# A change to a kernel

A Trainium2 kernel in Tile for eight cores. Each change is traced through the code before it is run; then its result is given, and at the end why.

## The reference

~~~python
import numpy as np
import jax
import jax.numpy as jnp
def _softmax(x, axis=-1):
    return jax.nn.softmax(x, axis=axis)
def _gelu(x):
    return jax.nn.gelu(x, approximate=True)
def _silu(x):
    return jax.nn.silu(x)
def _sigmoid(x):
    return jax.nn.sigmoid(x)
def _layernorm(x, axis=-1, eps=1e-05):
    m = jnp.mean(x, axis=axis, keepdims=True)
    v = jnp.var(x, axis=axis, keepdims=True)
    return (x - m) / jnp.sqrt(v + eps)
def _scatter_add(tgt, idx, src, axis=0):
    return tgt.at[idx].add(src)
def _segment_sum(src, seg, n):
    return jax.ops.segment_sum(src, seg, n)
kernel_name = 'mk_seq_postln_d1_jaxref_r8_cc7ee3'
def setup_float32(seed: int=0):
    np.random.seed(seed)
    _w = jnp.asarray
    def _L0_attn_setup():
        import jax, jax.numpy as jnp
        import numpy as np
        EMBED_DIM = 128
        NUM_HEADS = 16
        HEAD_DIM = EMBED_DIM // NUM_HEADS
        WL_CHANNELS = 16
        BATCH = 1
        SEQ = 128
        KERR = 2.7e-18 * 1000000.0
        SCALE = 1.0 / np.sqrt(HEAD_DIM)
        W_INIT = 0.02
        key = jax.random.key(0)
        ks = jax.random.split(key, 7)
        x = jax.random.normal(ks[0], (BATCH, SEQ, EMBED_DIM), dtype=jnp.float32)
        Wq = jax.random.normal(ks[1], (EMBED_DIM, EMBED_DIM), dtype=jnp.float32) * W_INIT
        Wk = jax.random.normal(ks[2], (EMBED_DIM, EMBED_DIM), dtype=jnp.float32) * W_INIT
        Wv = jax.random.normal(ks[3], (EMBED_DIM, EMBED_DIM), dtype=jnp.float32) * W_INIT
        Wo = jax.random.normal(ks[4], (EMBED_DIM, EMBED_DIM), dtype=jnp.float32) * W_INIT
        bq = jnp.zeros((EMBED_DIM,), jnp.float32)
        bk = jnp.zeros((EMBED_DIM,), jnp.float32)
        bv = jnp.zeros((EMBED_DIM,), jnp.float32)
        bo = jnp.zeros((EMBED_DIM,), jnp.float32)
        phase_modulators = jax.random.normal(ks[5], (WL_CHANNELS, NUM_HEADS), dtype=jnp.float32)
        interference_weights = jnp.ones((WL_CHANNELS,), jnp.float32)
        return {'x': x, 'Wq': Wq, 'bq': bq, 'Wk': Wk, 'bk': bk, 'Wv': Wv, 'bv': bv, 'Wo': Wo, 'bo': bo, 'phase_modulators': phase_modulators, 'interference_weights': interference_weights}
    _L0_attn_in = _L0_attn_setup()
    def _L0_ffn_setup():
        import jax, jax.numpy as jnp
        import numpy as np
        TOP_K = 2
        key = jax.random.key(0)
        ks = jax.random.split(key, 5)
        B, T, D, F, E = (2, 256, 128, 512, 8)
        x = jax.random.normal(ks[0], (B, T, D), dtype=jnp.float32)
        router_w = jax.random.normal(ks[1], (D, E + 1), dtype=jnp.float32) * 0.02
        router_b = jax.random.normal(ks[2], (E + 1,), dtype=jnp.float32) * 0.02
        w1 = jax.random.normal(ks[3], (E, D, F), dtype=jnp.float32) * 0.02
        w2 = jax.random.normal(ks[4], (E, F, D), dtype=jnp.float32) * 0.02
        return {'x': x, 'router_w': router_w, 'router_b': router_b, 'w1': w1, 'w2': w2}
    _L0_ffn_in = _L0_ffn_setup()
    _d = {'L0_attn_x': _L0_attn_in['x'], 'L0_attn_Wq': _L0_attn_in['Wq'], 'L0_attn_bq': _L0_attn_in['bq'], 'L0_attn_Wk': _L0_attn_in['Wk'], 'L0_attn_bk': _L0_attn_in['bk'], 'L0_attn_Wv': _L0_attn_in['Wv'], 'L0_attn_bv': _L0_attn_in['bv'], 'L0_attn_Wo': _L0_attn_in['Wo'], 'L0_attn_bo': _L0_attn_in['bo'], 'L0_attn_phase_modulators': _L0_attn_in['phase_modulators'], 'L0_attn_interference_weights': _L0_attn_in['interference_weights'], 'L0_ffn_router_w': _L0_ffn_in['router_w'], 'L0_ffn_router_b': _L0_ffn_in['router_b'], 'L0_ffn_w1': _L0_ffn_in['w1'], 'L0_ffn_w2': _L0_ffn_in['w2']}
    _x0 = _d['L0_attn_x']
    _d['L0_attn_x'] = jax.random.normal(jax.random.fold_in(jax.random.key(0), 1), (4, 1024, 128), dtype=_x0.dtype)
    del _x0
    return _d
def reference_float32(L0_attn_x, L0_attn_Wq, L0_attn_bq, L0_attn_Wk, L0_attn_bk, L0_attn_Wv, L0_attn_bv, L0_attn_Wo, L0_attn_bo, L0_attn_phase_modulators, L0_attn_interference_weights, L0_ffn_router_w, L0_ffn_router_b, L0_ffn_w1, L0_ffn_w2):
    def _L0_attn_ref(x, Wq, bq, Wk, bk, Wv, bv, Wo, bo, phase_modulators, interference_weights):
        import jax, jax.numpy as jnp
        import numpy as np
        EMBED_DIM = 128
        NUM_HEADS = 16
        HEAD_DIM = EMBED_DIM // NUM_HEADS
        WL_CHANNELS = 16
        BATCH = 1
        SEQ = 128
        KERR = 2.7e-18 * 1000000.0
        SCALE = 1.0 / np.sqrt(HEAD_DIM)
        W_INIT = 0.02
        B, S, E = x.shape
        H, D = (NUM_HEADS, HEAD_DIM)
        def proj(W, b):
            y = jnp.einsum('bse,ef->bsf', x, W) + b
            return y.reshape(B, S, H, D).transpose(0, 2, 1, 3)
        Q = proj(Wq, bq)
        K = proj(Wk, bk)
        V = proj(Wv, bv)
        cos_pm = jnp.cos(phase_modulators)
        def wl_step(acc, wl):
            cpm, iw = wl
            m = cpm[None, :, None, None]
            Qw = Q * m
            Kw = K * m
            scores = jnp.einsum('bhqd,bhkd->bhqk', Qw, Kw) * SCALE
            scores = scores * jnp.cos(KERR * scores * scores)
            attn = jax.nn.softmax(scores, axis=-1)
            out = jnp.einsum('bhqk,bhkd->bhqd', attn, V)
            return (acc + out * iw, None)
        acc0 = jnp.zeros((B, H, S, D), x.dtype)
        acc, _ = jax.lax.scan(wl_step, acc0, (cos_pm, interference_weights))
        combined = acc / WL_CHANNELS
        combined = combined.transpose(0, 2, 1, 3).reshape(B, S, E)
        return jnp.einsum('bse,ef->bsf', combined, Wo) + bo
    def _L0_ffn_ref(x, router_w, router_b, w1, w2):
        import jax, jax.numpy as jnp
        import numpy as np
        TOP_K = 2
        E = w1.shape[0]
        logits = x @ router_w + router_b
        probs = jax.nn.softmax(logits, axis=-1)
        top_v, top_i = jax.lax.top_k(probs, TOP_K)
        gates = jnp.sum(jax.nn.one_hot(top_i, E + 1, dtype=x.dtype) * top_v[..., None], axis=-2)
        h = jax.nn.gelu(jnp.einsum('btd,edf->ebtf', x, w1), approximate=False)
        y = jnp.einsum('ebtf,efd->ebtd', h, w2)
        out = jnp.einsum('bte,ebtd->btd', gates[..., :E], y) + gates[..., E:] * x
        return out
    x = L0_attn_x
    x = _layernorm(x + _L0_attn_ref(x, L0_attn_Wq, L0_attn_bq, L0_attn_Wk, L0_attn_bk, L0_attn_Wv, L0_attn_bv, L0_attn_Wo, L0_attn_bo, L0_attn_phase_modulators, L0_attn_interference_weights), axis=-1)
    x = _layernorm(x + _L0_ffn_ref(x, L0_ffn_router_w, L0_ffn_router_b, L0_ffn_w1, L0_ffn_w2), axis=-1)
    return x
_drawn_inputs = setup_float32
def setup_float32(seed=0):
    import zlib
    import numpy as np
    out = dict(_drawn_inputs(seed))
    spreads = {'L0_attn_bq': (0.0, 0.8),
     'L0_attn_bk': (0.0, 0.8),
     'L0_attn_bv': (0.0, 0.375),
     'L0_attn_bo': (0.0, 0.1),
     'L0_attn_interference_weights': (1.0, 0.6)}
    factors = {'L0_attn_Wq': 8.0,
     'L0_attn_Wk': 8.0,
     'L0_attn_Wv': 8.0,
     'L0_attn_Wo': 2.925,
     'L0_attn_phase_modulators': 8.0,
     'L0_ffn_router_w': 6.429,
     'L0_ffn_router_b': 8.0,
     'L0_ffn_w1': 5.623,
     'L0_ffn_w2': 5.541}
    for name, (base, spread) in spreads.items():
        noise = np.random.default_rng([zlib.crc32(name.encode()), seed]).standard_normal(out[name].shape)
        drawn = base * np.exp(spread * noise) if base else spread * noise
        out[name] = jnp.asarray(drawn.astype(out[name].dtype))
    for name, factor in factors.items():
        out[name] = (out[name] * factor).astype(out[name].dtype)
    return out
def setup_inputs():
    return {k: jnp.asarray(v).astype(jnp.bfloat16) for k, v in setup_float32(0).items()}
def reference(**inputs):
    out = reference_float32(**{k: v.astype(jnp.float32) for k, v in inputs.items()})
    return jax.tree.map(lambda v: v.astype(jnp.bfloat16), out)
~~~

## The kernel

This version passes the check below. Parts that the changes do not touch are left out, as marked.

~~~python
import math
import ml_dtypes
import numpy as np
from concourse import bass, mybir
N_CORES = 8
H, W, D = 16, 16, 8
E_DIM = 128
SEQ, QN = 1024, 512
KT = SEQ // 128
QC = QN // 128
J = 3
NE, F = 8, 512
EPS = 1e-5
LOG2E = 1.0 / math.log(2.0)
T_SCALE = LOG2E / math.sqrt(D) * 256.0
MAGIC = 12582912.0
TWO_PI = 2.0 * math.pi
TWO_PI_HI = 6.28125
PI_HI = 3.140625
KERR = 2.7e-18 * 1000000.0
LIMIT = (100.0 * 256.0 / T_SCALE) ** 2
VS = 32 * H
BF = mybir.dt.bfloat16
# ... lines 24 to 29 left out
AX = mybir.AxisListType
NT = 2 * H
AHEAD, SKEW, POOL_END, ACT_END, LATE = 1, 4, 3, 2, 0.5
PA_BUFS, UD_BUFS, UP_BUFS, NZ_BUFS, NM_BUFS = 4, 6, 3, 12, 3
# ... lines 34 to 38 left out
def plan():
    STEP, DT, LAT = 0.265, 0.02, 0.25
    chans = [(T, (T + k) % 4, i) for T in range(NT) for i in range(2) for k in range(4)]
    lin = []
    chan_left, mm_left = [8] * NT, [0] * NT
    ops = []
    free = dict(PE=0.0, ACT=0.2, DVE=1.4, POOL=0.0)
    done = {}
    queue = {g: [] for g in range(4)}
    cur = {g: None for g in range(4)}
    bufs = dict(ACT=PA_BUFS, DVE=UD_BUFS, POOL=UP_BUFS)
    owner, sc_free, rel = {}, [0.0, 0.0], []
    score_n, evac_n, full_prev = 0, 0, False
    norm_q, rb_out, wo_q, wo_cnt = [], [], [], 0
    nz_free, nm_free = NZ_BUFS, NM_BUFS
# ... lines 54 to 62 stand in the diff
        else:
            pre["PE"].append((("nrm", n), 0.15, 0.0, ("hi", n), False))
        if k > 6:
            c = k - 7
            pre["PE" if c % 2 else "DVE"].append((("chk", c), 0.5, 0.0, ("chk", c - 1) if c else ("nrm", 11), False))
    nz_done, zc_done, norm_n = 0, 0, 0
    t = 0.0
    def have(key, lat=LAT):
        return key in done and done[key] + lat <= t
    def load(g, dur):
        soon = sum(1.0 if done["tile", k] <= t + dur + 0.3 else LATE for k in queue[g])
        return KT * soon + (KT - cur[g][1] if cur[g] else 0)
    def oldest():
        return min(k[0] for k in chans + lin)
    def pick(on_act, dur):
# ... lines 78 to 83 left out
        cand = [k for k in cand if have(("evac", k[0] // 2, 3), 0.1)]
# ... lines 85 to 87 left out
        T = k[0]
        if k[:3] in chans:
            chans.remove(k[:3])
            chan_left[T] -= 1
            mm_left[T] += KT if on_act else J * KT
# ... lines 93 to 97 left out
    def release_t16(k):
        h = k[0] // 2
        if not any(c[0] // 2 == h for c in chans + lin):
            done["t16", h] = max(free.values())
    def run(eng, dur, op, key=None):
        ops.append((t, len(ops), op))
# ... lines 104 to 106 left out
    while wo_cnt < NT:
# ... lines 108 to 110 left out
        for eng in pre:
            if free[eng] <= t and pre[eng]:
                key, dur, t0, dep, sc = pre[eng][0]
                if t >= t0 and (dep is None or have(dep)):
                    ok = [x for x in sc_free if x <= t] if sc else [0]
                    if ok:
                        if sc:
                            sc_free.remove(ok[0])
                        pre[eng].pop(0)
                        run(eng, dur, key, key)
                        if key[0] == "lo" or (key[0] == "hi" and key[1] >= 9):
                            sc_free.append(t + dur + LAT)
                        if eng == "PE":
# ... lines 124 to 130 stand in the diff
            elif evac_n < 4 * H and have(("score", h, c)):
                run("ACT", 0.905, ("evac", h, c), ("evac", h, c))
                sc_free.append(t + 0.905 + LAT)
                evac_n += 1
            elif bufs["ACT"] and len(chans) > ACT_END:
                k = pick(True, 3.6)
                if k:
                    bufs["ACT"] -= 1
                    owner[k] = "ACT"
                    run("ACT", 3.6, ("aexp", k), ("tile", k))
                    queue[k[1]].append(k)
                    release_t16(k)
        if free["DVE"] <= t:
            a, b = next(g for g in GROUPS if g[0] <= min(zc_done, NT) - 1 < g[1]) if zc_done else (0, 99)
            if zc_done == b and ("recip", a) not in done and have(("zc", b - 1)):
                run("DVE", 2.2 if b - a == 8 else 1.1, ("recip", a), ("recip", a))
                norm_q += list(range(a, b))
            elif rb_out and have(("rb", rb_out[0])) and nm_free:
                T = rb_out.pop(0)
                nm_free -= 1
                nz_free += 1
                run("DVE", 0.67, ("norm", T), ("norm", T))
                sc_free.append(t + 0.67 + LAT)
                wo_q.append(T)
        for eng, dur in (("DVE", 1.2), ("POOL", 3.65)):
            if free[eng] <= t and bufs[eng] and (eng == "DVE" or len(chans) * J + len(lin) > POOL_END):
                k = pick(False, dur)
                if k:
                    bufs[eng] -= 1
                    owner[k] = eng
                    run(eng, dur, ("lexp", k, eng == "POOL"), ("tile", k))
                    queue[k[1]].append(k)
                    release_t16(k)
        if free["PE"] <= t:
# ... lines 165 to 171 stand in the diff
                full_prev = True
            elif zc_done < nz_done and have(("nz", zc_done)) and (zc_done not in [g[0] for g in GROUPS] or zc_done == 0
                                                                 or have(("recip", [g[0] for g in GROUPS if g[1] == zc_done][0]))):
                run("PE", 0.3 if n_chunks(grp(zc_done)) == 2 else 0.6, ("zc", zc_done), ("zc", zc_done))
                zc_done += 1
                full_prev = True
            elif norm_q and sc_ok and have(("recip", grp(norm_q[0])[0])) and (
                    len(rb_out) == 0 and (t - done.get(("norm", norm_q[0] - 1), 0) > 5 or nz_free < 3 or score_n == 4 * H)):
                T = norm_q.pop(0)
                sc_free.remove(sc_ok[0])
                run("PE", 0.3 if n_chunks(grp(T)) == 2 else 0.6, ("rb", T), ("rb", T))
                rb_out.append(T)
                full_prev = True
            elif wo_q and have(("norm", wo_q[0])):
                T = wo_q.pop(0)
                nm_free += 1
                run("PE", 0.4, ("wo", T, wo_cnt == NT - 1))
                wo_cnt += 1
                full_prev = True
            else:
                mms = []
                for g in range(4):
                    if cur[g] is None:
                        ready = sorted((done["tile", k] + LAT, n) for n, k in enumerate(queue[g])
                                       if (k[0] < 2 or have(("nz", k[0] - 2))) and (owner[k] == "ACT" or have(("vscale", k[3]))))
# ... lines 197 to 199 left out
                    if cur[g]:
# ... lines 201 to 203 left out
                        mms.append([k, kt, False, False])
                        if mm_left[T] == 0 and chan_left[T] == 0:
                            done["pv", T] = t + STEP
                        if kt == KT - 1:
                            rel.append((t + STEP + LAT, owner[k]))
# ... lines 209 to 211 left out
                if mms:
                    run("PE", STEP + (0.109 if full_prev else 0.0), ("pv", mms))
# ... lines 214 to 218 left out
    for mm in (mm for _, _, op in ops if op[0] == "pv" for mm in op[1]):
# ... lines 220 to 222 left out
    for mm in ends.values():
        mm[3] = True
    return [op for _, _, op in ops]
def _tables():
    scales = [float(np.float32(2.0 ** (-j / J)).astype(ml_dtypes.bfloat16)) for j in range(J)]
    shifts = [-math.log2(a) for a in scales]
    p = np.arange(128)
    ident = np.eye(128, dtype=np.float32)
    sel = np.zeros((128, 248), np.float32)
    for s in range(8):
        sel[16 * s + 8, 120 + s] = 1.0
    seliw = np.zeros((128, 2, 128), np.float32)
    for par in range(2):
        for s in range(8):
            w = 4 * (2 * par + s % 2) + s // 2
            seliw[w, par, 16 * s:16 * s + 16] = 1.0 / W
    blk = (p[:, None] // 8 == np.arange(16)[None, :]).astype(np.float32)
    tab = np.concatenate([sel, blk, seliw.reshape(128, -1)], 1)
    r = (p % 32) // 8
    masks = np.stack([-(r == 1).astype(np.float32), -(r == 2).astype(np.float32)], 1)
    return scales, shifts, tab.astype(ml_dtypes.bfloat16), masks, ident
def input_shard_spec():
    return {"L0_attn_x": (("core_a", "core_b"), None, None)}
def kernel(tc, ins, outs):
    nc = tc.nc
    scales, shifts, tab_np, masks_np, ident_np = _tables()
    x = ins["L0_attn_x"]
    out = outs[0]
    ident_d = nc.inline_tensor(ident_np.astype(ml_dtypes.bfloat16))
    tab_d = nc.inline_tensor(tab_np)
    mask_d = nc.inline_tensor(masks_np.astype(np.float32))
    identf_d = nc.inline_tensor(ident_np)
    def row(name):
        return ins[name][:].rearrange("(o n) -> o n", o=1)
    half = nc.sync.partition_id() % 2
    with tc.sbuf_pool(name="const", bufs=1) as cp, \
            tc.psum_pool(name="ps", bufs=1) as pp, \
# ... lines 260 to 283 stand in the diff
        nc.sync.dma_start(out=braw[:, 1, :], in_=row("L0_attn_bk"))
# ... lines 285 to 293 stand in the diff
        nc.sync.dma_start(out=rb[:], in_=row("L0_ffn_router_b"))
# ... lines 295 to 313 stand in the diff
        KTt = [cp.tile([128, SEQ], BF, name=f"KT{i}") for i in range(4)]
        projs, his, sqs = {}, {}, {}
        half_pe = nc.tensor.partition_id() % 2
        xq_cols = xkT[:, bass.ds(half_pe * QN, QN)]
        def vblk(j, k0, k1, lo, hi):
            return vst[:, 16 + (j * KT + k0) * VS:16 + (j * KT + k1) * VS].rearrange("p (a m) -> p a m", m=32)[:, :, lo:hi]
        def wblk(n, i):
            return wpad[:, n, 4 * i:4 * i + 4].rearrange("p g r d -> p (g r d)")
        def pad_heads(eng, dst, src, n, h0, h1):
            eng.tensor_copy(dst[:, n, h0:h1], src[:, n, D * h0:D * h1].rearrange("p (h d) -> p h d", d=D).unsqueeze(2).to_broadcast([src.shape[0], h1 - h0, 4, D]))
        def emit_proj(n):
            if n < 9:
                i, m, cc = n // 3 + 1, min(n % 3, 1), max(n % 3 - 1, 0)
                w_ = wblk(m, i)
            else:
                i, m, cc = 0, min(n - 9, 1), max(n - 10, 0)
                w_ = wraw[:, m, :]
# ... lines 331 to 349 stand in the diff
            split_lo(dst, projs[n][:], his[n], m, i)
        warm = cp.tile([128, 1024], BF, name="warm")
        def keep_busy(n, tag, bufs):
            ps = pp.tile([128, 512], F32, name="warmp", tag=tag, bufs=bufs)
            for _ in range(n):
                nc.tensor.matmul(ps[:], lhsT=warm[:, 0:128], rhs=warm[:, bass.ds(half_pe * QN, QN)], start=True, stop=True)
        with tc.manual_schedule(engines=ENGINES):
            nc.vector.memset(warm[:], 0.0)
            keep_busy(4, "zc", 1)
            nc.gpsimd.memset(vst[:, J * KT * VS:], 0.0)
            nc.gpsimd.memset(vst[:, 12 * VS:24 * VS].rearrange("p (a m) -> p a m", m=32)[:, :, 0:16], 0.0)
            pad_heads(nc.gpsimd, wpad, wraw, 0, 0, 4)
            pad_heads(nc.gpsimd, wpad, wraw, 1, 0, 4)
            for j in range(J):
# ... lines 364 to 388 stand in the diff
                (nc.scalar.copy if hv == 0 else nc.vector.tensor_copy)(xkT[:, 512 * hv:512 * hv + 512], tp[:])
            bps = pp.tile([128, 10], F32, name="bps", tag="wo", bufs=1)
            for n in range(2):
                for i in range(4):
                    nc.tensor.matmul(bps[:, 4 * n + i:4 * n + i + 1], lhsT=bpad[:, n, 4 * i:4 * i + 4].rearrange("p g r d -> p (g r d)"), rhs=ones[:, 0:1], start=True, stop=True)
                nc.tensor.matmul(bps[:, 8 + n:9 + n], lhsT=braw[:, n, :], rhs=ones[:, 0:1], start=True, stop=True)
# ... lines 395 to 401 stand in the diff
                nc.tensor.matmul(ps[:], lhsT=wblk(m, 0), rhs=xkT[:, 512 * cc:512 * cc + 512] if m else xq_cols, start=True, stop=True)
                blocks.append((KTt[0][:, 512 * cc:512 * cc + 512] if m else QT[0][:], ps, split_hi(ps[:], m, 0), m))
            for hv in range(2):
                ps = pp.tile([128, 512], F32, name="pv0", tag="wo" if hv == 0 else "pv", bufs=1 + hv)
                for c in range(4):
                    kt = 4 * hv + c
# ... lines 408 to 424 stand in the diff
                nc.vector.tensor_scalar(vblk(j, 4 * hv, 4 * hv + 4, 0, 8), src[hv], scales[j], None, op0=ALU.mult)
            for hv in range(2):
                nc.vector.scalar_tensor_tensor(vblk(j, 4 * hv, 4 * hv + 4, 9, 16), src[hv][:, :, 0:7], scales[j],
                                               vblk(j, 4 * hv, 4 * hv + 4, 0, 7), op0=ALU.mult, op1=ALU.subtract)
        iwc = cp.tile([128, 2], F32, name="iwc")
        flag = cp.tile([1, 1], I32, name="flag")
# ... lines 431 to 463 stand in the diff
        pools = {}
        def col_of(T, g, i):
            w, h = 4 * (2 * (T % 2) + i) + g, T // 2
# ... lines 467 to 472 stand in the diff
            for b in range(2):
                kt = 2 * c + b
                nc.tensor.matmul(ps[:, 512 * b:512 * b + 512], lhsT=KTt[i][32 * g:32 * g + 24, 128 * kt:128 * kt + 128],
                                 rhs=QT[i][32 * g:32 * g + 24, :], start=True, stop=True)
        def emit_evac(h, c):
            nc.scalar.activation(t16s[h][:, 1024 * c:1024 * c + 1024], scs[h, c][:], ACT.Copy, scale=T_SCALE)
        def emit_act_exp(key):
            T, g, i, j = key
            tiles[key] = pt = wp.tile([128, SEQ * QN // 128], BF, name="pa", bufs=PA_BUFS)
            nc.scalar.activation(pt[:], t16s[T // 2][:], ACT.Exp, scale=cexp[:, col_of(T, g, i)])
        def emit_lin_exp(key, on_pool):
            T, g, i, j = key
            if on_pool:
                ut = wp.tile([128, SEQ * QN // 128], I16, name="up", bufs=UP_BUFS)
            else:
                ut = wp.tile([128, SEQ * QN // 128], I16, name="ud", bufs=UD_BUFS)
            tiles[key] = ut.bitcast(BF)
            (nc.gpsimd if on_pool else nc.vector).tensor_scalar(
                ut[:], t16s[T // 2][:], cdve[:, col_of(T, g, i)], 16256.0 + 128.0 * shifts[j], op0=ALU.mult, op1=ALU.add)
        def emit_pv(mms):
            for (T, g, i, j), kt, first, last in mms:
                if T not in pvs:
                    pvs[T] = pp.tile([128, QN], F32, name="pv", tag="pv", bufs=2)
                base = (j * KT + kt) * VS + 32 * (T // 2) + (16 if i == 0 else 0)
# ... lines 497 to 507 stand in the diff
            n, nch = b - a, n_chunks((a, b))
            cw, rows = QN // nch, 128 // nch
            if T == a:
                zcs[a] = pp.tile([128, cw], F32, name="zc", tag="zc", bufs=1)
                if 8 * n < rows:
                    nc.tensor.matmul(zcs[a][:], lhsT=fill[:, n - 1, :], rhs=ones[:], start=True, stop=False)
            for c in range(nch):
                off = rows * c + 8 * (T - a)
                nc.tensor.matmul(zcs[a][:], lhsT=sel[:, 120 - off:248 - off], rhs=nzs[T][:, cw * c:cw * c + cw],
                                 start=(T == a and c == 0 and 8 * n == rows), stop=(T == b - 1 and c == nch - 1))
        def emit_recip(a):
# ... lines 519 to 525 stand in the diff
            a, b = grp(T)
            nch = n_chunks((a, b))
            cw, rows = QN // nch, 128 // nch
            rbps[T] = pp.tile([128, QN], F32, name="rbp", tag="sc", bufs=2)
            for c in range(nch):
                nc.tensor.matmul(rbps[T][:, cw * c:cw * c + cw], lhsT=selb[:, rows * c // 8 + T - a, :], rhs=rs[a][:], start=True, stop=True)
# ... lines 532 to 538 stand in the diff
                pools["wo"] = pp.tile([128, QC, E_DIM], F32, name="wo", tag="wo", bufs=1)
                for c in range(QC):
                    nc.tensor.matmul(pools["wo"][:, c, :], lhsT=ones[:], rhs=bo[:], start=(c == 0), stop=False)
            wo = pools["wo"]
            for c in range(QC):
                nc.tensor.matmul(wo[:, c, :], lhsT=nms[T][:, 128 * c:128 * c + 128], rhs=woe[:, T // 2, :],
# ... lines 545 to 551 stand in the diff
                emitters[op[0]](*op[1:])
        w1 = tp16.tile([128, NE, F], BF, name="w1", tag="t16", bufs=2)
        w2 = tp16.tile([128, NE, 4, E_DIM], BF, name="w2", tag="t16", bufs=2)
        nc.sync.dma_start(out=w1[:], in_=ins["L0_ffn_w1"][:, :, :].rearrange("e d f -> d e f"))
# ... lines 556 to 562 stand in the diff
            with tc.sbuf_pool(name="redo", bufs=1) as fp:
                att = fp.tile([128, H, QC, D], F32, name="att")
                iwr = fp.tile([128, W], BF, name="iwr")
                iwf = fp.tile([128, W], F32, name="iwf")
                wof = fp.tile([128, E_DIM], BF, name="wof")
                bof = fp.tile([128, E_DIM], BF, name="bof")
                qd = tc.dram_tile([H * QC * 32, 128], BF, name="qd")
                kd = tc.dram_tile([H * 32, SEQ], BF, name="kd")
                for i in range(4):
# ... lines 572 to 574 left out
                nc.sync.dma_start(out=iwr[:], in_=ins["L0_attn_interference_weights"][:].partition_broadcast(128))
                nc.sync.dma_start(out=wof[:], in_=ins["L0_attn_Wo"][:, :])
                nc.sync.dma_start(out=bof[:], in_=ins["L0_attn_bo"][:].partition_broadcast(128))
                nc.vector.tensor_scalar(iwf[:], iwr[:], 1.0 / W, None, op0=ALU.mult)
                with tc.For_i(0, H * QC, 1) as n:
                    qh = fp.tile([24, 128], BF, name="qh")
                    kh = fp.tile([24, SEQ], BF, name="kh")
                    nc.sync.dma_start(out=qh[:], in_=qd[bass.ds(n * 32, 24), :])
                    nc.sync.dma_start(out=kh[:], in_=kd[bass.ds((n // QC) * 32, 24), :])
                    acc = fp.tile([128, SEQ], F32, name="facc")
                    s0 = fp.tile([128, SEQ], F32, name="fs0")
                    sps = pp.tile([128, 1024], F32, name="fsc", tag="sc", bufs=2)
                    for b in range(2):
                        nc.tensor.matmul(sps[:, 512 * b:512 * b + 512], lhsT=qh[:], rhs=kh[:, 512 * b:512 * b + 512], start=True, stop=True)
                    nc.scalar.activation(s0[:], sps[:], ACT.Copy, scale=1.0 / math.sqrt(D))
                    nc.vector.memset(acc[:], 0.0)
                    with tc.For_i(0, W, 1) as w:
                        s_ = fp.tile([128, SEQ], F32, name="fs")
                        z_ = fp.tile([128, SEQ], F32, name="fz")
                        n_ = fp.tile([128, SEQ], F32, name="fn")
                        cw = fp.tile([128, 1], F32, name="fcw")
                        nmx_ = fp.tile([128, 1], F32, name="fm")
                        sm_ = fp.tile([128, 1], F32, name="fsum")
                        nc.vector.tensor_scalar(cw[:], cexp[:, bass.ds(w * H + n // QC, 1)], 256.0 * LOG2E, None, op0=ALU.mult)
                        nc.vector.tensor_scalar(s_[:], s0[:], cw[:], None, op0=ALU.mult)
                        nc.vector.scalar_tensor_tensor(z_[:], s_[:], KERR, s_[:], op0=ALU.mult, op1=ALU.mult)
                        nc.vector.tensor_scalar(n_[:], z_[:], 1.0 / TWO_PI, MAGIC, op0=ALU.mult, op1=ALU.add)
                        nc.vector.tensor_scalar(n_[:], n_[:], MAGIC, None, op0=ALU.subtract)
                        nc.vector.scalar_tensor_tensor(z_[:], n_[:], -TWO_PI_HI, z_[:], op0=ALU.mult, op1=ALU.add)
                        nc.vector.scalar_tensor_tensor(z_[:], n_[:], -(TWO_PI - TWO_PI_HI), z_[:], op0=ALU.mult, op1=ALU.add)
                        nc.vector.tensor_scalar(z_[:], z_[:], 3.1415925, -3.1415925, op0=ALU.min, op1=ALU.max)
                        nc.vector.scalar_tensor_tensor(z_[:], z_[:], -1.0, z_[:], op0=ALU.mult, op1=ALU.max)
                        nc.vector.tensor_scalar(z_[:], z_[:], -1.0, math.pi / 2, op0=ALU.mult, op1=ALU.add)
                        nc.scalar.activation(z_[:], z_[:], ACT.Sin)
                        nc.vector.tensor_tensor(s_[:], s_[:], z_[:], op=ALU.mult)
                        nc.vector.tensor_reduce(nmx_[:], s_[:], axis=AX.X, op=ALU.max)
                        nc.vector.tensor_scalar(s_[:], s_[:], nmx_[:], None, op0=ALU.subtract)
                        nc.scalar.activation(s_[:], s_[:], ACT.Exp, accum_out=sm_[:])
                        nc.vector.reciprocal(sm_[:], sm_[:])
                        nc.vector.tensor_tensor(sm_[:], sm_[:], iwf[:, bass.ds(w, 1)], op=ALU.mult)
                        nc.vector.scalar_tensor_tensor(acc[:], s_[:], sm_[:], acc[:], op0=ALU.mult, op1=ALU.add)
                    op_ = pp.tile([128, D], F32, name="fo", tag="zc", bufs=1)
                    pt_ = fp.tile([128, SEQ], BF, name="fp")
                    for hv in range(2):
                        tps = pp.tile([128, 512], F32, name="ft", tag="pv", bufs=2)
                        for kt in range(4):
                            nc.tensor.transpose(tps[:, 128 * kt:128 * kt + 128], acc[:, 512 * hv + 128 * kt:512 * hv + 128 * kt + 128], identf[:])
                        nc.vector.tensor_copy(pt_[:, 512 * hv:512 * hv + 512], tps[:])
                    for kt in range(KT):
                        nc.tensor.matmul(op_[:], lhsT=pt_[:, 128 * kt:128 * kt + 128], rhs=vst[:, kt * VS:kt * VS + VS][:, bass.ds((n // QC) * 32 + 16, D)],
                                         start=(kt == 0), stop=(kt == KT - 1))
                    nc.vector.tensor_copy(att[:].rearrange("p h c d -> p (h c d)")[:, bass.ds(n * D, D)], op_[:])
                tps = pp.tile([128, 512], F32, name="ft2", tag="pv", bufs=2)
                fat = fp.tile([128, 512], BF, name="fat")
                attc = fp.tile([128, QC, E_DIM], F32, name="attc")
                nc.vector.tensor_copy(attc[:].rearrange("p c (h d) -> p c h d", h=H), att[:].rearrange("p h c d -> p c h d"))
                for c in range(QC):
                    nc.tensor.transpose(tps[:, 128 * c:128 * c + 128], attc[:, c, :], identf[:])
                nc.vector.tensor_copy(fat[:], tps[:])
                rps = pp.tile([128, QC, E_DIM], F32, name="fr", tag="zc", bufs=1)
                for c in range(QC):
                    nc.tensor.matmul(rps[:, c, :], lhsT=fat[:, 128 * c:128 * c + 128], rhs=wof[:], start=True, stop=True)
                nc.vector.tensor_tensor(res[:], xq[:], bof[:].unsqueeze(1).to_broadcast([128, QC, E_DIM]), op=ALU.add)
                nc.vector.tensor_tensor(res[:], res[:], rps[:], op=ALU.add)
        with tc.sbuf_pool(name="tail", bufs=1, reuse_waits="tile") as wp:
# ... lines 640 to 646 left out
            x1 = wp.tile([128, QC, E_DIM], F32, name="x1")
            x1T = wp.tile([128, QN], BF, name="x1T")
            x1L = wp.tile([128, QN], BF, name="x1L")
            pr = wp.tile([128, QC, NE + 1], F32, name="pr")
# ... lines 651 to 674 left out
            def touch(func):
# ... lines 676 to 758 left out
~~~

## The check

Each version is built for the chip and then run in the instruction-level simulator with its race detector on. The run must end, and the outputs must be finite and agree with the reference within bounds. A version can fail by a data race, a semaphore race, a deadlock, NaN or inf, wrong values, a read of memory that it has not written, or a refusal by the build. The simulator fills memory that was never written with NaN and refuses most reads of bytes that still belong to an earlier tile. Tile gives a tile its slot at its first write; tiles of one tag take their slots in the order in which the code first writes them, while other ready work may be reordered; a deadlock over slots is found when the kernel is built. The race detector takes semaphore waits and drains, with what follows from them, as order. Queue order serves between TensorE's matmuls and transposes, except in the row-tile case below; on another engine it does not order a compute instruction's write after an earlier compute instruction's read, whatever the distance. It also counts as data races, when nothing orders them, two engines on one PSUM bank and 32-partition quadrant, reads included; two matmuls from different row tiles of one tiling mode into one bank and quadrant; and two Pool instructions in which different Q7 cores both read or both write the same 16 partitions, the cores being counted from each operand's start partition. A wait on an engine's compute instruction covers its earlier compute instructions. Most reads of SBUF or PSUM bytes last written under another tensor's name are refused, padding included.

## Change 1, to the kernel above

~~~diff
--- before.py
+++ after.py
@@ -54,9 +54,8 @@
     pre = dict(PE=[], ACT=[], DVE=[], POOL=[])
     for j in range(J):
         pre["DVE"].append((("vscale", j), 2.3, 4.5 * j, None, False))
-    pre["ACT"].append((("touch",), 1.4, 0.0, ("evac", 0, 3), False))
     for k, n in enumerate((9, 10, 11, 0, 1, 2, 3, 4, 5, 6, 7, 8)):
-        pre["PE"].append((("proj", n), 0.25, 6.0 + 1.1 * k, None, True))
+        pre["PE"].append((("proj", n), 0.25, 11.6 + 2.6 * k, None, True))
         pre["ACT"].append((("hi", n), 0.5, 0.0, ("proj", n), False))
         if n < 9:
             pre["DVE"].append((("lo", n), 0.66, 0.0, ("hi", n), False))
@@ -124,7 +123,7 @@
                             full_prev = True
         if free["ACT"] <= t:
             h, c = divmod(evac_n, 4)
-            if nz_done < NT and have(("pv", nz_done)) and nz_free and not any(pre.values()):
+            if nz_done < NT and have(("pv", nz_done)) and nz_free:
                 nz_free -= 1
                 run("ACT", 0.48, ("nz", nz_done), ("nz", nz_done))
                 nz_done += 1
@@ -165,7 +164,7 @@
             h, c = divmod(score_n, 4)
             sc_ok = [x for x in sc_free if x <= t]
             op = None
-            if score_n < 4 * H and sc_ok and (h < 2 or have(("t16", h - 2))):
+            if score_n < 4 * H and sc_ok and (h < 2 or have(("t16", h - 2))) and (h < 4 or have(("lo", 3 * (h // 4) - 1))):
                 sc_free.remove(sc_ok[0])
                 run("PE", 0.64, ("score", h, c), ("score", h, c))
                 score_n += 1
@@ -260,24 +259,37 @@
             tc.sbuf_pool(name="scores", bufs=1) as tp16:
         wp_cm = tc.sbuf_pool(name="work", bufs=1)
         wp = wp_cm.__enter__()
-        sp_cm = tc.sbuf_pool(name="setup", bufs=1)
-        sp = sp_cm.__enter__()
-        xk = sp.tile([128, KT, E_DIM], BF, name="xk")
-        ident = sp.tile([128, 128], BF, name="ident")
-        pmb = sp.tile([128, W * H], BF, name="pmb")
-        wraw = sp.tile([128, 3, 128], BF, name="wraw")
-        braw = sp.tile([1, 3, 128], BF, name="braw")
+        nz_cm = tc.sbuf_pool(name="norm", bufs=1)
+        nzp = nz_cm.__enter__()
+        def slot(name):
+            return nzp.tile([128, 1024], BF, name=name, tag="nz", bufs=NZ_BUFS)
+        xk = slot("xk")[:].rearrange("p (c e) -> p c e", c=KT)
+        bpad = slot("bpad")[0:1, :].rearrange("p (n h r d) -> p n h r d", n=2, h=H, r=4)
+        raw = slot("raw")
+        braw = raw[0:1, 0:384].rearrange("p (n e) -> p n e", n=3)
+        iw16 = raw[0:16, 384:385]
+        pmb = raw[:, 512:768]
+        ident = raw[:, 768:896]
+        coef = slot("coef")
+        kk, c2 = coef[:, 0:512].bitcast(F32), coef[:, 512:1024].bitcast(F32)
+        xkT = slot("xkT")
+        wpad = slot("wpad")[:].rearrange("p (n h r d) -> p n h r d", n=2, h=H, r=4)
+        hi_ts = slot("hi_t")
+        sq_ts = slot("sq")
+        misc = slot("misc")
+        tab = misc[:, 0:520]
+        wraw = misc[:, 520:904].rearrange("p (n e) -> p n e", n=3)
+        scratch = misc[:, 904:906].bitcast(F32)
+        norms = slot("norms")[:].bitcast(F32)
         mask = cp.tile([128, 2], F32, name="mask")
-        tab = sp.tile([128, tab_np.shape[1]], BF, name="tab")
         identf = cp.tile([128, 128], F32, name="identf")
-        iw16 = sp.tile([16, 1], BF, name="iw16")
         bo = cp.tile([1, 128], BF, name="bo")
         xq = cp.tile([128, QC, E_DIM], BF, name="xq")
         rw = cp.tile([128, NE + 1], BF, name="rw")
         rb = cp.tile([1, NE + 1], BF, name="rb")
-        nc.sync.dma_start(out=xk[:].rearrange("p (u c) e -> p u (c e)", u=2), in_=x[0].rearrange("(u p c) e -> p u (c e)", u=2, p=128))
-        nc.scalar.dma_start(out=pmb[:], in_=ins["L0_attn_phase_modulators"][:, :].rearrange("w h -> (w h)").partition_broadcast(128))
-        nc.sync.dma_start(out=ident[:], in_=ident_d[:, :])
+        nc.sync.dma_start(out=xk.rearrange("p (u c) e -> p u (c e)", u=2), in_=x[0].rearrange("(u p c) e -> p u (c e)", u=2, p=128))
+        nc.scalar.dma_start(out=pmb, in_=ins["L0_attn_phase_modulators"][:, :].rearrange("w h -> (w h)").partition_broadcast(128))
+        nc.sync.dma_start(out=ident, in_=ident_d[:, :])
         nc.scalar.dma_start(out=wraw[:, 0, :], in_=ins["L0_attn_Wq"][:, :])
         nc.sync.dma_start(out=wraw[:, 1, :], in_=ins["L0_attn_Wk"][:, :])
         nc.sync.dma_start(out=braw[:, 0, :], in_=row("L0_attn_bq"))
@@ -285,9 +297,9 @@
         nc.sync.dma_start(out=mask[:], in_=mask_d[:, :])
         nc.sync.dma_start(out=wraw[:, 2, :], in_=ins["L0_attn_Wv"][:, :])
         nc.sync.dma_start(out=braw[:, 2, :], in_=row("L0_attn_bv"))
-        nc.sync.dma_start(out=tab[:], in_=tab_d[:, :])
+        nc.sync.dma_start(out=tab, in_=tab_d[:, :])
         nc.sync.dma_start(out=identf[:], in_=identf_d[:, :])
-        nc.sync.dma_start(out=iw16[:], in_=ins["L0_attn_interference_weights"][:].rearrange("(n o) -> n o", o=1))
+        nc.sync.dma_start(out=iw16, in_=ins["L0_attn_interference_weights"][:].rearrange("(n o) -> n o", o=1))
         nc.sync.dma_start(out=bo[:], in_=row("L0_attn_bo"))
         nc.sync.dma_start(out=xq[:], in_=x[0, bass.ds(half * QN, QN), :].rearrange("(p c) e -> p c e", p=128))
         nc.sync.dma_start(out=rw[:], in_=ins["L0_ffn_router_w"][:, :])
@@ -295,19 +307,14 @@
         woe = cp.tile([128, H, 128], BF, name="woe")
         wo_v = ins["L0_attn_Wo"][:, :].rearrange("(h d) e -> d h e", d=D)
         ENGINES = {mybir.EngineType.PE, mybir.EngineType.Activation, mybir.EngineType.DVE, mybir.EngineType.Pool}
-        scratch = sp.tile([128, 1], F32, name="scratch")
         sel = cp.tile([128, 248], F32R, name="sel")
         selb = cp.tile([128, 16, 128], F32R, name="selb")
         fill = cp.tile([1, 2, 128], BF, name="fill")
         ones = cp.tile([1, 128], BF, name="ones")
-        wpad = sp.tile([128, 2, 16, 4, 8], BF, name="wpad")
-        bpad = sp.tile([1, 2, 16, 4, 8], BF, name="bpad")
         vst = cp.tile([128, J * KT * VS + 16], BF, name="vst")
-        c2 = sp.tile([128, W * H], F32, name="c2")
-        kk = sp.tile([128, W * H], F32, name="kk")
         cexp = cp.tile([128, W * H], F32, name="cexp")
         cdve = cp.tile([128, W * H], F32, name="cdve")
-        xkT = sp.tile([128, SEQ], BF, name="xkT")
+        hi_n = [0]
         bcol = cp.tile([128, 10], F32, name="bcol")
         mbc = cp.tile([128, 8], F32, name="mbc")
         QT = [cp.tile([128, QN], BF, name=f"QT{i}") for i in range(4)]
@@ -331,19 +338,20 @@
             projs[n] = pp.tile([128, 512], F32, name="pj", tag="sc", bufs=2)
             nc.tensor.matmul(projs[n][:], lhsT=w_, rhs=xq_cols if m == 0 else xkT[:, 512 * cc:512 * cc + 512], start=True, stop=True)
         def split_hi(ps, m, i):
-            hi_t = sp.tile([128, 512], BF, name="hi_t", bufs=2)
-            nc.scalar.activation(hi_t[:], ps, ACT.Identity, bias=mbc[:, 4 * m + i:4 * m + i + 1], scale=mask[:, m:m + 1])
+            hi_t = hi_ts[:, 512 * (hi_n[0] % 2):512 * (hi_n[0] % 2) + 512]
+            hi_n[0] += 1
+            nc.scalar.activation(hi_t, ps, ACT.Identity, bias=mbc[:, 4 * m + i:4 * m + i + 1], scale=mask[:, m:m + 1])
             return hi_t
         def split_lo(dst, ps, hi_t, m, i):
-            nc.vector.scalar_tensor_tensor(dst, ps, bcol[:, 4 * m + i:4 * m + i + 1], hi_t[:], op0=ALU.add, op1=ALU.add)
+            nc.vector.scalar_tensor_tensor(dst, ps, bcol[:, 4 * m + i:4 * m + i + 1], hi_t, op0=ALU.add, op1=ALU.add)
         def emit_hi(n):
             if n < 9:
                 i, m = n // 3 + 1, min(n % 3, 1)
                 his[n] = split_hi(projs[n][:], m, i)
             else:
                 m = min(n - 9, 1)
-                sqs[n] = sp.tile([128, 512], BF, name="sq", bufs=2)
-                nc.scalar.activation(sqs[n][:], projs[n][:], ACT.Square, bias=bcol[:, 8 + m:9 + m])
+                sqs[n] = sq_ts[:, 512 * (n % 2):512 * (n % 2) + 512]
+                nc.scalar.activation(sqs[n], projs[n][:], ACT.Square, bias=bcol[:, 8 + m:9 + m])
         def emit_lo(n):
             i, m, cc = n // 3 + 1, min(n % 3, 1), max(n % 3 - 1, 0)
             dst = QT[i][:] if m == 0 else KTt[i][:, 512 * cc:512 * cc + 512]
@@ -364,25 +372,25 @@
                 nc.gpsimd.memset(vblk(j, 0, KT, 8, 9), scales[j])
             for n in range(2):
                 pad_heads(nc.gpsimd, wpad, wraw, n, 4, 16)
-            nc.gpsimd.tensor_copy(selb[:].rearrange("p v (s m) -> p (v s) m", m=16), ident[:].unsqueeze(2).to_broadcast([128, 128, 16]))
+            nc.gpsimd.tensor_copy(selb[:].rearrange("p v (s m) -> p (v s) m", m=16), ident.unsqueeze(2).to_broadcast([128, 128, 16]))
             nc.gpsimd.tensor_copy(sel[:], tab[:, 0:248])
             nc.gpsimd.memset(fill[:], 1.0)
             for n in range(2):
                 nc.gpsimd.memset(fill[:, n, :].rearrange("p (c r) -> p c r", c=4)[:, :, 0:8 * n + 8], 0.0)
             nc.gpsimd.memset(woe[:], 0.0)
             nc.vector.memset(ones[:], 1.0)
-            nc.vector.memset(scratch[:], 0.0)
-            nc.scalar.activation(scratch[:], scratch[:], ACT.Sin)
+            nc.vector.memset(scratch, 0.0)
+            nc.scalar.activation(scratch, scratch, ACT.Sin)
             nc.vector.memset(vst[:, 0:12 * VS].rearrange("p (a m) -> p a m", m=32)[:, :, 0:16], 0.0)
-            nc.vector.tensor_scalar(kk[:], pmb[:], 1.0 / math.pi, MAGIC, op0=ALU.mult, op1=ALU.add)
-            nc.vector.tensor_scalar(kk[:], kk[:], MAGIC, None, op0=ALU.subtract)
-            nc.vector.scalar_tensor_tensor(c2[:], kk[:], -PI_HI, pmb[:], op0=ALU.mult, op1=ALU.add)
-            nc.vector.scalar_tensor_tensor(c2[:], kk[:], -(math.pi - PI_HI), c2[:], op0=ALU.mult, op1=ALU.add)
-            nc.vector.tensor_scalar(c2[:], c2[:], 3.1415925, -3.1415925, op0=ALU.min, op1=ALU.max)
+            nc.vector.tensor_scalar(kk, pmb, 1.0 / math.pi, MAGIC, op0=ALU.mult, op1=ALU.add)
+            nc.vector.tensor_scalar(kk, kk, MAGIC, None, op0=ALU.subtract)
+            nc.vector.scalar_tensor_tensor(c2, kk, -PI_HI, pmb, op0=ALU.mult, op1=ALU.add)
+            nc.vector.scalar_tensor_tensor(c2, kk, -(math.pi - PI_HI), c2, op0=ALU.mult, op1=ALU.add)
+            nc.vector.tensor_scalar(c2, c2, 3.1415925, -3.1415925, op0=ALU.min, op1=ALU.max)
             for hv in range(2):
                 tp = pp.tile([128, 512], BF, name="tp", tag="pv", bufs=2)
                 for c in range(4):
-                    nc.tensor.transpose(tp[:, 128 * c:128 * c + 128], xk[:, 4 * hv + c, :], ident[:])
+                    nc.tensor.transpose(tp[:, 128 * c:128 * c + 128], xk[:, 4 * hv + c, :], ident)
                 if hv == 1:
                     for n in range(2):
                         pad_heads(nc.vector, bpad, braw, n, 0, 16)
@@ -395,7 +403,7 @@
             nc.vector.tensor_copy(bcol[:], bps[:])
             for n in range(2):
                 nc.vector.tensor_scalar(mbc[:, 4 * n:4 * n + 4], bcol[:, 4 * n:4 * n + 4], mask[:, n:n + 1], None, op0=ALU.mult)
-            nc.scalar.activation(c2[:], c2[:], ACT.Sin)
+            nc.scalar.activation(c2, c2, ACT.Sin)
             blocks, vps = [], []
             for m, cc, tag, bufs in ((0, 0, "zc", 1), (1, 0, "pv", 2), (1, 1, "sc", 2)):
                 ps = pp.tile([128, 512], F32, name="pj0", tag=tag, bufs=bufs)
@@ -408,17 +416,14 @@
                     nc.tensor.matmul(ps[:, 128 * c:128 * c + 128], lhsT=xkT[:, 128 * kt:128 * kt + 128], rhs=wraw[:, 2, :], start=True, stop=False)
                     nc.tensor.matmul(ps[:, 128 * c:128 * c + 128], lhsT=ones[:], rhs=braw[:, 2, :], start=False, stop=True)
                 vps.append(ps)
-            nc.vector.tensor_tensor(c2[:], c2[:], c2[:], op=ALU.mult)
+            nc.vector.tensor_tensor(c2, c2, c2, op=ALU.mult)
             for dst, ps, hi_t, m in blocks:
                 split_lo(dst, ps[:], hi_t, m, 0)
-            nc.vector.tensor_scalar(cdve[:], c2[:], -0.5, 0.5, op0=ALU.mult, op1=ALU.add)
-            nc.vector.tensor_scalar(cexp[:], c2[:], -math.log(2.0) / 256.0, math.log(2.0) / 256.0, op0=ALU.mult, op1=ALU.add)
+            nc.vector.tensor_scalar(cdve[:], c2, -0.5, 0.5, op0=ALU.mult, op1=ALU.add)
+            nc.vector.tensor_scalar(cexp[:], c2, -math.log(2.0) / 256.0, math.log(2.0) / 256.0, op0=ALU.mult, op1=ALU.add)
         for s in range(8):
             nc.sync.dma_start(out=woe[16 * s:16 * s + 8, :, :], in_=wo_v)
             nc.sync.dma_start(out=woe[16 * s + 9:16 * s + 16, :, :], in_=wo_v[0:7])
-        def emit_touch():
-            nc.scalar.activation(scratch[:], scratch[:], ACT.Exp)
-            keep_busy(12, "zc", 1)
         def emit_vscale(j):
             src = [vps[hv][:].rearrange("p (a d) -> p a d", d=D) for hv in range(2)]
             for hv in range(2):
@@ -431,33 +436,33 @@
         chk = {}
         def emit_nrm(n):
             if n == 9:
-                chk["np"] = pp.tile([128, KT + QC, H], F32, name="nps", tag="zc", bufs=1)
+                chk["np"] = pp.tile([128, KT + QC, H], F32, name="nps", tag="wo", bufs=1)
             for c in range(4):
                 nc.tensor.matmul(chk["np"][:, 4 * (n - 9) + c, :], lhsT=sqs[n][:, 128 * c:128 * c + 128], rhs=tab[:, 248:264], start=True, stop=True)
         def emit_chk(k):
             if k == 0:
-                chk["nm"] = sp.tile([128, 2, H], F32, name="nm")
+                chk["nm"] = norms[:, 0:32].rearrange("p (n h) -> p n h", n=2)
                 for n, (a, b) in enumerate(((0, QC), (QC, QC + KT))):
                     nc.vector.tensor_reduce(chk["nm"][:, n, :], chk["np"][:, a:b, :].rearrange("p c h -> p h c"), axis=AX.X, op=ALU.max)
             elif k == 1:
-                chk["nmp"] = pp.tile([16, 2, 128], F32, name="nmp", tag="zc", bufs=1)
+                chk["nmp"] = pp.tile([16, 2, 128], F32, name="nmp", tag="wo", bufs=1)
                 for n in range(2):
                     nc.tensor.transpose(chk["nmp"][:, n, :], chk["nm"][:, n, :], identf[:])
             elif k == 2:
-                nmx = sp.tile([16, 2], F32, name="nmx")
-                chk["pr"] = sp.tile([16, 1], F32, name="nprod")
-                nc.vector.tensor_reduce(nmx[:], chk["nmp"][:], axis=AX.X, op=ALU.max)
-                nc.vector.tensor_tensor(chk["pr"][:], nmx[:, 0:1], nmx[:, 1:2], op=ALU.mult)
+                nmx = norms[0:16, 32:34]
+                chk["pr"] = norms[0:16, 34:35]
+                nc.vector.tensor_reduce(nmx, chk["nmp"][:], axis=AX.X, op=ALU.max)
+                nc.vector.tensor_tensor(chk["pr"], nmx[:, 0:1], nmx[:, 1:2], op=ALU.mult)
             elif k == 3:
-                npt = pp.tile([128, 18], F32, name="npt", tag="zc", bufs=1)
+                npt = pp.tile([128, 18], F32, name="npt", tag="wo", bufs=1)
                 chk["pt"], chk["iw"] = npt[0:1, 0:16], npt[:, 16:18]
-                nc.tensor.transpose(chk["pt"], chk["pr"][:], identf[0:16, 0:16])
+                nc.tensor.transpose(chk["pt"], chk["pr"], identf[0:16, 0:16])
                 for par in range(2):
-                    nc.tensor.matmul(chk["iw"][:, par:par + 1], lhsT=tab[0:16, 264 + 128 * par:392 + 128 * par], rhs=iw16[:], start=True, stop=True)
+                    nc.tensor.matmul(chk["iw"][:, par:par + 1], lhsT=tab[0:16, 264 + 128 * par:392 + 128 * par], rhs=iw16, start=True, stop=True)
             else:
-                nmax = sp.tile([1, 1], F32, name="nmax")
-                nc.vector.tensor_reduce(nmax[:], chk["pt"], axis=AX.X, op=ALU.max)
-                nc.vector.tensor_scalar(flag[:], nmax[:], LIMIT, None, op0=ALU.is_le)
+                nmax = norms[0:1, 35:36]
+                nc.vector.tensor_reduce(nmax, chk["pt"], axis=AX.X, op=ALU.max)
+                nc.vector.tensor_scalar(flag[:], nmax, LIMIT, None, op0=ALU.is_le)
                 nc.vector.tensor_scalar(flag[:], flag[:], -1.0, 1.0, op0=ALU.mult, op1=ALU.add)
                 nc.vector.tensor_copy(iwc[:], chk["iw"])
         t16s, scs, tiles, pvs, nzs, zcs, rs, rbps, nms = {}, {}, {}, {}, {}, {}, {}, {}, {}
@@ -467,6 +472,8 @@
             return slice(w * H + h, w * H + h + 1)
         def emit_score(h, c):
             i, g = h // 4, h % 4
+            if (h, c) == (1, 0):
+                keep_busy(8, "zc", 1)
             if c == 0:
                 t16s[h] = tp16.tile([128, SEQ * QN // 128], I16, name="t16", bufs=2)
             ps = scs[h, c] = pp.tile([128, 1024], F32, name="sc", tag="sc", bufs=2)
@@ -497,11 +504,7 @@
                 nc.tensor.matmul(pvs[T][32 * g:32 * g + 32, :], lhsT=vst[:, base:base + 32],
                                  rhs=tiles[T, g, i, j][:, 512 * kt:512 * kt + 512], start=first, stop=last)
         def emit_nz(T):
-            if T == 0:
-                sp_cm.__exit__(None, None, None)
-                pools["cm"] = tc.sbuf_pool(name="norm", bufs=1, reuse_waits="tile")
-                pools["nz"] = pools["cm"].__enter__()
-            nzs[T] = pools["nz"].tile([128, QN], F32R, name="nz", bufs=NZ_BUFS)
+            nzs[T] = nzp.tile([128, QN], F32R, name="nz", bufs=NZ_BUFS)
             nc.scalar.copy(nzs[T][:], pvs[T][:])
         def emit_zc(T):
             a, b = grp(T)
@@ -519,7 +522,7 @@
             if a == GROUPS[-1][0]:
                 keep_busy(4, "pv", 2)
             cw = QN // n_chunks(grp(a))
-            rs[a] = pools["nz"].tile([128, cw], F32R, name="r", bufs=2)
+            rs[a] = nzp.tile([128, cw], F32R, name="r", bufs=2)
             with nc.allow_low_precision(reason="float32r holds what the matmul reads"):
                 nc.vector.reciprocal(rs[a][:], zcs[a][:])
         def emit_rb(T):
@@ -532,7 +535,7 @@
         def emit_norm(T):
             if T == NT - 1:
                 keep_busy(3, "pv", 2)
-            nms[T] = pools["nz"].tile([128, QN], BF, name="nm", bufs=NM_BUFS)
+            nms[T] = nzp.tile([128, QN], BF, name="nm", bufs=NM_BUFS)
             nc.vector.scalar_tensor_tensor(nms[T][:], nzs[T][:].bitcast(F32), iwc[:, T % 2:T % 2 + 1], rbps[T][:], op0=ALU.mult, op1=ALU.mult)
         def emit_wo(T, last):
             if "wo" not in pools:
@@ -545,7 +548,7 @@
                                  start=False, stop=last and c == QC - 1)
         emitters = dict(score=emit_score, evac=emit_evac, aexp=emit_act_exp, lexp=emit_lin_exp, pv=emit_pv, nz=emit_nz,
                         zc=emit_zc, recip=emit_recip, rb=emit_rb, norm=emit_norm, wo=emit_wo,
-                        touch=emit_touch, vscale=emit_vscale, proj=emit_proj, hi=emit_hi, lo=emit_lo, nrm=emit_nrm, chk=emit_chk)
+                        vscale=emit_vscale, proj=emit_proj, hi=emit_hi, lo=emit_lo, nrm=emit_nrm, chk=emit_chk)
         res = cp.tile([128, QC, E_DIM], F32, name="res")
         with tc.manual_schedule(engines=ENGINES):
             for op in plan():
@@ -556,7 +559,7 @@
         nc.sync.dma_start(out=w2[:], in_=ins["L0_ffn_w2"][:, :, :].rearrange("e (c p) d -> p e c d", p=128))
         for c in range(QC):
             nc.vector.tensor_tensor(res[:, c, :], xq[:, c, :], pools["wo"][:, c, :], op=ALU.add)
-        pools["cm"].__exit__(None, None, None)
+        nz_cm.__exit__(None, None, None)
         wp_cm.__exit__(None, None, None)
         unsafe = nc.values_load(flag[:], min_val=0, max_val=1, skip_runtime_bounds_check_because="the flag is the result of a comparison")
         with tc.If(unsafe, preferred_fallthrough_block=False):
~~~

### Trace

1. Hunks in order.
- `plan()`: the `touch` entry goes; `proj` start times become `11.6 + 2.6 * k`; the `nz` branch loses `not any(pre.values())`; scores with h >= 4 gain `have(("lo", 3 * (h // 4) - 1))`.
- Allocation: pool `setup` is replaced by pool `norm`, opened early. Ten setup buffers become `slot(...)` tiles of [128, 1024] BF, 2048 bytes per partition, tag `nz`, 12 slots. `braw`, `iw16`, `pmb`, `ident`, `kk`, `c2`, `tab`, `wraw`, `scratch` become views.
- `split_hi`: the two-buffer tile `hi_t` becomes alternate halves of the single tile `hi_ts`, chosen by `hi_n[0] % 2`. `sq` likewise, by `n % 2`.
- Setup arithmetic: the same operations on views.
- `emit_touch` goes; `keep_busy(8, "zc", 1)` comes at score (1, 0).
- `nps`, `nmp`, `npt` move from PSUM tag `zc` to `wo`; the small check tiles become columns of `norms`.
- `emit_nz` no longer opens a pool; `r` and `nm` come from `nzp`; the pool exit is renamed.

2. `plan` gating. For h = 4 the new test asks for `lo` 2, for h = 8 `lo` 5, for h = 12 `lo` 8. `emit_lo` gives i = n // 3 + 1, so n = 0, 1, 2 fill QT[1] and both halves of KTt[1], and n = 8 ends KTt[3]. The writers stand before the score reads. `emit_norm` reads `iwc`, which only `chk` 4 writes, and the old `nz` gate is gone. A norm still needs a `recip`, which needs all of its group's `zc`. The last `proj` is not before 11.6 + 28.6 = 40.2, with `chk` 4 after it. The value of GROUPS stands in omitted lines, so this order is not established in full here.

3. View layout. `raw`: braw 0:384, iw16 at 384, pmb 512:768, ident 768:896, all disjoint. `misc`: tab is 248 + 16 + 256 = 520 columns, wraw 520:904, scratch 904:906, at byte 1808, a multiple of 4, so the F32 view obeys the SBUF start-alignment rule of the Trainium skill. `coef`: two halves of 512 BF, 256 F32 each, equal to W * H. `norms`: 0:32, 32:34, 34, 35 in F32. Each is written by a DMA, a memset or a VectorE result before its first read; `scratch` has its memset just ahead of the Sin.

4. Slots and space. Ten setup tiles in 12 slots. `norms` gets its slot only at `chk` 0. `xk`, `bpad` and `coef` have their last readers in the setup block, so three slots come back early, besides the three not taken by then. Until the checks end, `xkT`, `wpad`, `hi_t`, `sq`, `misc` and `raw` may hold six, and `norms` one. Five remain for `nz`; at 8 channels per T, with ACT needing 3.6 for a channel and DVE 3 × 1.2, about three T end before 41. No cycle appears. The norm pool keeps its 12 slots and stands alone where `setup` and later `norm` stood, so the peak does not grow.

5. PSUM tag `wo`, one buffer. Occupants in order: `bps`, `pv0` for hv = 0, then `nps`, `nmp`, `npt`, then the output `wo`. `pv0` is read until `vscale` 2, placed near 9.0 and ahead of every `lo` in the DVE list, whereas `nrm` 9 follows a `proj` not earlier than 11.6. `nps` is read by `chk` 0 before `chk` 1 writes `nmp`, then `chk` 2 reads `nmp` before `npt` is written. This chain holds. The `warmp` tile at score (1, 0) has no reader, and the `zc` bank's earlier `pj0` is read by `split_hi` and `split_lo` of the setup, so it is released.

6. `sq` halves. n = 9, 10, 11 take halves 1, 0, 1. In the PE list the order is proj 9, nrm 9, proj 10, nrm 10, proj 11; `hi` 11 depends on proj 11, so it is emitted after nrm 9 has read half 1. Nothing is lost there.

7. `hi_t` halves in the setup. Can a half be rewritten in program order before its reader? The loop is `for m, cc, tag, bufs in ((0, 0, "zc", 1), (1, 0, "pv", 2), (1, 1, "sc", 2))`, and each trip calls `split_hi(ps[:], m, 0)` inside `blocks.append`. By hand:
- trip 0 (Q): `hi_n[0]` = 0, columns 0:512, then 1;
- trip 1 (K, first half): columns 512:1024, then 2;
- trip 2 (K, second half): 2 % 2 = 0, columns 0:512 again.
Only afterwards does `for dst, ps, hi_t, m in blocks: split_lo(dst, ps[:], hi_t, m, 0)` read. No `split_lo` stands between trips 0 and 2. So the stored view of block 0 names bytes that block 2's activation has already replaced.

8. Does anything make the third write wait, as the old code did? Earlier, each call made a new tile `hi_t` with bufs=2; the third tile had to wait for the first one's slot, which the first `split_lo` released. Now there is one tile, and dependencies follow the order of the instructions: the read of columns 0:512 by `split_lo` 0 comes after the write of trip 2 and is ordered after it. No race arises, and no NaN, since the bytes are written and finite. The value is simply the wrong one.

9. Size of the effect. `masks` holds -(r == 1) for m = 0 and -(r == 2) for m = 1. For Q the rows r == 1 should become q minus its bf16 rounding; they now get q + 0, the whole q. Rows r == 2 get q minus a rounded k instead of q. Against K, whose rows r = 0 and 1 are k and whose row 2 is the small remainder, the sum over 24 rows becomes q·k + q·k plus a small term: scores about doubled. This holds for QT[0], that is heads 0 to 3, for all 512 queries. KTt[0] is right, as block 1 has its own half and block 2 reads its own write.

10. Can the softmax hide it? Wq has a spread near 0.02 × 8 = 0.16 over 128 inputs, so q and k are near 2, and scores of order 4 at the largest modulators. Doubling reshapes the attention of a quarter of the heads. The flag comes from `sq`, computed from `wraw` projections, so it does not notice and the redo branch does not repair it.

11. Later `lo`/`hi` pairs. From n = 0 on, `hi_n` continues at 3; projections are spaced 2.6 apart, and `hi` n + 2 normally follows `lo` n. This is secondary.

12. Weighing. The open point is GROUPS in step 2, a possibility only. The lost block 0 remainder in steps 7 to 9 occurs on every schedule, since program order fixes it, and it raises nothing before the comparison. The forecast is finite outputs that disagree with the reference.

Verdict before the run: it gives wrong values (chance of passing: 4 in 100).

### Result

The version gave wrong values.

~~~text
AssertionError: relative error 2.200224e-01 > 2e-2
assert 0.2200223836355543 < 0.02
~~~

## Trying a fix

Step 7 found it: setup's third `split_hi` reuses columns 0:512 of `hi_ts` before the first `split_lo` reads them. Likely this gives the 0.22 against 0.02. The third result needs bytes of its own; `sq_ts` stands idle until the `sq` writes.

~~~diff
--- before.py
+++ after.py
@@ -339,5 +339,5 @@
             nc.tensor.matmul(projs[n][:], lhsT=w_, rhs=xq_cols if m == 0 else xkT[:, 512 * cc:512 * cc + 512], start=True, stop=True)
         def split_hi(ps, m, i):
-            hi_t = hi_ts[:, 512 * (hi_n[0] % 2):512 * (hi_n[0] % 2) + 512]
+            hi_t = (sq_ts if hi_n[0] == 2 else hi_ts)[:, 512 * (hi_n[0] % 2):512 * (hi_n[0] % 2) + 512]
             hi_n[0] += 1
             nc.scalar.activation(hi_t, ps, ACT.Identity, bias=mbc[:, 4 * m + i:4 * m + i + 1], scale=mask[:, m:m + 1])
~~~

All three setup results now survive until their `split_lo`. `sq` 10 rewrites the borrowed half only afterwards, and ten slot tiles still fit 12 slots. In `plan`, proj n + 2 needs a score buffer that `lo` n returned, so later halves alternate safely. The open risk is a second fault behind the wrong values, such as a norm placed too early through GROUPS; it looks small, since the run reached its comparison with finite outputs. Chance of passing: 92 in 100.

The patched version passed the check.

The pass confirms that three residuals written before the first is read need three places: the patch cures the fault, but the patched version was not run on a chip. It adds no wait in the setup loop and keeps the change. `sq_ts` now takes its slot in the setup block and is no longer private to the squares, so `sq` 10 must follow the last setup `split_lo`. Running block 0's `split_lo` before the third `split_hi` would also mend it, at the price of a wait there.

## Why change 1 failed

The deciding rule is from the code: a view of one tile keeps no earlier contents, and ordering follows the instructions as written. In the original, `hi_t` was a new tile per call with `bufs=2`, so the third write waited for the first reader. A chip would compute the same wrong scores, as the order of writes and reads alone makes them.

The trace in hindsight. The forecast was right, by the real cause. Step 7 decided it, running the three calls by hand; steps 8 and 9 hold as well.

Step 1 is false in "Ten setup buffers become `slot(...)` tiles": thirteen tiles declared at the start plus `hi_t`, `sq`, `nm`, `nmx`, `nprod` and `nmax` make nineteen names, packed into ten slots.

Step 2 rested on the left-out GROUPS, and step 4's "about three T end before 41" was an estimate. Step 4's "the three not taken by then" is also off for the failing version: at the end of the setup block neither `sq` nor `norms` has been written, so with the two spare slots four were not taken; the five left for `nz` still hold. The patched version differs only in the one line, so its pass settles, for the check, the `nz` gate, the slots, the `wo` bank and the later halves of step 11. The trace named no second fault, and none showed.

To carry over. When rotating tiles with `bufs=2` become alternate halves of one tile, count the writes made before the first read: a third write no longer waits for the first reader but replaces its data.
